# A change to a kernel

A Trainium2 kernel in raw Bass. Each change is traced through the code before it is run; then its result is given, and at the end why.

## The inputs

From the reference program:

~~~python
kernel_name = 'mk_gnn_resnorm_d4_gnn_r64_8f796e'
~~~

The reference program's inputs, by name, type and shape:

~~~text
x: float32 [100000, 32]
src: int32 [25000]
dst: int32 [25000]
edge_attr_3: float32 [25000, 3]
edge_attr_5: float32 [25000, 5]
edge_type_86: int32 [25000]
edge_weight: float32 [25000]
edge_weight1: float32 [25000, 1]
L0_gnn_W: float32 [32, 32]
L0_gnn_b: float32 [32]
L0_gnn_gamma: float32 [32]
L0_gnn_beta: float32 [32]
L1_gnn_weight: float32 [16, 32, 32]
L1_gnn_w_comp: float32 [86, 16]
L1_gnn_self_loop_weight: float32 [32, 32]
L1_gnn_A1_w: float32 [32, 32]
L1_gnn_A1_b: float32 [32]
L1_gnn_A2_w: float32 [32, 32]
L1_gnn_A2_b: float32 [32]
L1_gnn_rel_emb: float32 [86, 32]
L3_gnn_W: float32 [6, 8, 8]
~~~

## The kernel

This version passes the check below. Parts that the changes do not touch are left out, as marked.

~~~python
from contextlib import ExitStack
import concourse.bass as bass
from concourse import mybir
N, E, D = 100000, 25000, 32
BLOCKS, TILES = 4, 7
BLOCK = TILES * 32
CHUNK = BLOCKS * BLOCK
CHUNKS = -(-E // CHUNK)
PAIRS = CHUNKS // 2
PT = 2 * TILES
PAIR = 2 * CHUNK
RING = 2
ROUNDS = PAIRS // RING
# ... lines 14 to 19 left out
BASES, RELS = 16, 86
SH = 9
PLANES = 6 + SH
# ... lines 23 to 26 left out
DSTEPS = 2 * PAIRS
DSTRIDE = (N - 128 * DK) // (DSTEPS - 1)
assert (N - 128 * DK) % (DSTEPS - 1) == 0 and CHUNKS == 2 * RING * ROUNDS and LEFT * STATK == N - STATS * 128 * STATK
# ... lines 30 to 33 left out
CUR, Q1, Q2, CO, QW = 0, 32, 64, 96, 112
def at(n):
    return slice(n, n + 1) if isinstance(n, int) else bass.ds(n, 1)
def whole(t):
    return t[tuple([slice(None)] * len(t.shape))]
def build(nc, x, src, dst, attr3, attr5, etype, ew, ew1, bgb_in, w_gcn, w2, w4, wq, relc, wcat, cg, wt,
# ... lines 40 to 43 left out
    with ctx:
        def sb(name, shape, dt=fp32):
            return ctx.enter_context(nc.sbuf_tensor(name, shape, dt))
        def sem(name):
            return ctx.enter_context(nc.semaphore(name))
        Z = sb("Z", [128, PAIRS, PT, 2 * D])
        P = sb("P", [128, PAIRS, PT, D])
# ... lines 51 to 57 left out
        scal = sb("scal", [128, PLANES, PAIRS, PT])
        srcs, dsts, degree, ends, weight, home = (scal[:, k] for k in range(6))
        dinv = sb("dinv", [128, PAIRS, PT])
        dis = sb("dis", [128, PAIRS, PT])
        endinv = sb("endinv", [128, PAIRS, PT])
        minus = sb("minus", [128, PAIRS, PT])
        norm2 = sb("norm2", [128, PAIRS, PT])
        i_src = sb("i_src", [128, PAIRS, PT], i32)
        i_dst = sb("i_dst", [128, PAIRS, PT], i32)
        i_aug = sb("i_aug", [128, PAIRS, PT], i32)
        i_out = sb("i_out", [128, PAIRS, PT], i32)
        i_ptr = sb("i_ptr", [128, PAIRS, PT], i32)
        i_home = sb("i_home", [128, PAIRS, PT], i32)
        idx2 = sb("idx2", [128, RING, PT], i32)
        trow = sb("trow", [128, PAIRS, PT, 4])
# ... lines 73 to 77 left out
        left = planes[:, 3 * PLANES * BLOCK:3 * PLANES * BLOCK + 7 * PAIRS * PT].rearrange("p (k c t) -> p k c t", k=7, t=PT)
# ... lines 79 to 81 left out
        cgs = wide[0:D, 0:6 * D * SH].rearrange("p (k f n) -> p k f n", k=6, f=D)
        bs2 = wide[0:D, 6 * D * SH:7 * D * SH].rearrange("p (f n) -> p f n", n=SH)
        by_rows = wide[0:ROWS, 7 * D * SH:]
# ... lines 85 to 92 left out
        oh = wide[:, 0:PAIR].rearrange("p (h e) -> p h e", h=2)
        types = wide[:, PAIR:2 * PAIR].bitcast(i32)
        prod = wide[:, 2 * PAIR:2 * PAIR + 4 * D * BASES].rearrange("p (q k n) -> p q k n", q=2, k=2)
        wide2 = sb("wide2", [128, PAIR + PT * (QW + D)])
        stx = wide2[:, 0:2 * STATK * D].rearrange("p (q k f) -> p q k f", q=2, f=D)
        sta = wide2[:, 2 * STATK * D:2 * STATK * (D + AUG)].rearrange("p (q k f) -> p q k f", q=2, f=AUG)
        fx = wide2[:, 0:PAIR].rearrange("p (q e) -> p q e", q=2)
        pz = wide2[:, PAIR:PAIR + PT * 2 * D].rearrange("p (t f) -> p t f", f=2 * D)
        cur = wide2[:, PAIR:PAIR + 2 * PT * D].rearrange("p (q t f) -> p q t f", q=2, f=D)
        qs = wide2[:, PAIR + 2 * PT * D:PAIR + PT * (QW + D)].rearrange("p (t f) -> p t f", f=QW - D)
# ... lines 103 to 116 left out
        ob = sb("ob", [128, PT, D])
        ca = sb("ca", [128, PT, BASES])
# ... lines 119 to 132 left out
        wqs = sb("wqs", [128, QW])
        relcs = sb("relcs", [128, D + BASES])
        wcs = sb("wcs", [128, D * BASES])
        relno = sb("relno", [128, 1])
        wts = sb("wts", [32, 6, D])
        bs = sb("bs", [128, D, SH])
        bank = [ctx.enter_context(nc.psum_tensor(f"bank{i}", [128, 512], fp32)) for i in range(8)]
        G = bank[7][0:32, 0:D + 1]
# ... lines 141 to 150 left out
        staged = each("staged", "D T A R O1 O2 O3 H")
        used = each("used", "A O1 O2 O3")
        stored = each("stored", "B R O1 O2 O3")
        turned = each("turned", "B R H")
        fx_set = each("fx_set", "B R H")
        var_set = each("var_set", "B R O3 H")
        std_set = each("std_set", "B R O3 H")
        gathered = {n: [sem(f"gathered_{n}{j}") for j in range(RING)] for n in "D T A R O1 O2 O3 H".split()}
        scattered = [sem(f"scattered{j}") for j in range(RING)]
        tabled = {n: [sem(f"tabled_{n}{j}") for j in range(RING)] for n in "B R O1 O2 O3".split()}
        (copied_a, gram_set, gram_used, pz_set, bn_out, bn_used, types_in, types_read, q_set, q_out, q_used, dot_set, tanh_set,
         xb_set_r, xb_used_r, xb_set_h, xb_used_h, rows_set) = (sem(n) for n in (
             "copied_a gram_set gram_used pz_set bn_out bn_used types_in types_read q_set q_out q_used dot_set tanh_set "
             "xb_set_r xb_used_r xb_set_h xb_used_h rows_set").split())
# ... lines 165 to 173 left out
        def hold(eng, semaphore, value, passed=None):
            if isinstance(value, int):
                if value > 0:
                    eng.wait_ge(semaphore, value)
            else:
                eng.wait_ge(semaphore, value)
                if passed is not None:
                    eng.sem_inc(passed, 1)
        def last(c):
            return isinstance(c, int) and c >= PAIRS
# ... lines 184 to 187 left out
        turns = ((bank[0], bank[1]), (bank[6], bank[7]))
# ... lines 189 to 191 left out
        def _(sp):
            for t, a in ((idn, ident), (own, own_in), (bown, own_blocks), (relno, relno_in), (wg, w_gcn), (w2s, w2), (w4s, w4), (wqs, wq),
                         (relcs, relc), (wcs, wcat), (cgs, cg), (wts, wt), (bgb, bgb_in.unsqueeze(0).broadcast_to([128, 3, D]))):
# ... lines 195 to 216 left out
            def load_stat(q, n0, parts):
                rows = x[n0:n0 + parts * STATK] if isinstance(n0, int) else x[bass.ds(n0, parts * STATK)]
                sp.dma_start(stx[0:parts, q], rows.rearrange("(p k) f -> p k f", k=STATK)).then_inc(stx_in[q], 16)
            def store_stat(q, n0, parts):
                rows = aug[n0:n0 + parts * STATK] if isinstance(n0, int) else aug[bass.ds(n0, parts * STATK)]
# ... lines 222 to 236 left out
            def store_table(name, table, c, j, rows):
                hold(sp, stored[name], c + 1)
                view = table.rearrange("(c p t) f -> c p t f", p=128, t=PT)[at(c)]
                sp.dma_start(view.rearrange("c p t f -> (c p) t f"), rows).then_inc(tabled[name][j], 16)
            def dense_rows(t, k):
                n = 128 * DK
                v = t[k * DSTRIDE:k * DSTRIDE + n] if isinstance(k, int) else t[bass.ds(k * DSTRIDE, n)]
                return v.rearrange("(p k) f -> p (k f)", k=DK)
            def dense_store(k):
                hold(sp, d_set, k + 1)
                sp.dma_start(dense_rows(out, k), do_).then_inc(d_out, 16)
            def dense_load(k):
                hold(sp, d_y, k)
                sp.dma_start(dx, dense_rows(x, k)).then_inc(d_in, 16)
            def b_round(r):
                for j in range(RING):
                    c = RING * r + j
                    store_table("B", tab_b, c, j, chunk(Z, c, D))
            rounds(sp, b_round)
            def load_types(c):
                n = min(PAIR, E - c * PAIR) if isinstance(c, int) else PAIR
                row = etype[c * PAIR:c * PAIR + n] if isinstance(c, int) else etype[bass.ds(c * PAIR, n)]
                hold(sp, types_read, c)
                sp.dma_start(types[:, 0:n], row.unsqueeze(0).broadcast_to([128, n])).then_inc(types_in, 16)
            def r_round(r):
                for j in range(RING):
                    c = RING * r + j
                    if not last(c + 1):
                        load_types(c + 1)
                    store_table("R", tab_r, c, j, chunk(Z, c, D))
            load_types(0)
            rounds(sp, r_round)
            dense_load(0)
# ... lines 270 to 280 stand in the diff
                    c = RING * r + j
                    store_table("O3", tab_o3, c, j, chunk(Z, c, D))
            rounds(sp, o3_round)
            sp.wait_ge(d_out, 16 * DSTEPS)
        @block.gpsimd
        def _(pool):
            def gather(name, table, rows, c, j, width=D):
                hold(pool, staged[name], c + 1, pool_passed)
                for t in range(PT):
                    nc.gpsimd.indirect_dma_start(
                        slot[:, j, t, 0:width], None, table, bass.IndirectOffsetOnAxis(ap=idx[:, j, t:t + 1], axis=0),
                        bounds_check=rows - 1, oob_is_err=False).then_inc(gathered[name][j], 16)
                if name == "R":
                    for t in range(PT):
                        nc.gpsimd.indirect_dma_start(
                            slot[:, j, t, D:2 * D], None, table, bass.IndirectOffsetOnAxis(ap=idx2[:, j, t:t + 1], axis=0),
                            bounds_check=rows - 1, oob_is_err=False).then_inc(gathered[name][j], 16)
            def gathers(name, table, rows, width=D):
                def body(r):
                    for j in range(RING):
                        gather(name, table, rows, RING * r + j, j, width)
                rounds(pool, body)
            gathers("D", x, N)
            for q in range(2):
                pool.wait_ge(aug_out[q], 16 * ((STATS + 2 - q) // 2))
# ... lines 306 to 317 left out
            for name, prev, table in (("R", "B", tab_b), ("O1", "R", tab_r), ("O2", "O1", tab_o1), ("O3", "O2", tab_o2)):
                for q in range(2):
                    pool.wait_ge(tabled[prev][q], 16 * PAIRS // 2)
                gathers(name, table, ROWS * BLOCK)
            for q in range(2):
                pool.wait_ge(tabled["O3"][q], 16 * PAIRS // 2)
            pool.wait_ge(d_out, 16 * DSTEPS)
# ... lines 325 to 330 left out
            def h_round(r):
                for j in range(RING):
                    c = RING * r + j
                    gather("H", tab_o3, ROWS * BLOCK, c, j)
                    if not (isinstance(c, int) and c == 0):
                        scatter(c - 1, (j - 1) % RING)
            rounds(pool, h_round)
            scatter(PAIRS - 1, (PAIRS - 1) % RING)
# ... lines 339 to 341 left out
        def _(act):
# ... lines 343 to 367 left out
            def a_round(r):
                for j in range(RING):
# ... lines 370 to 372 left out
                    if not last(c + RING):
# ... lines 374 to 378 left out
            def root(name, c, n=2 * PT):
                hold(act, var_set[name], c + 1)
                nc.scalar.activation(ystd[:, 0:n], yvar[:, 0:n], ACT.Sqrt, bias=eps[:, 0:1], scale=1.0 / D).then_inc(std_set[name], 1)
            def evacuate(name, c, h, k):
                a, b = turns[h]
                hold(act, turned[name], c + 1)
                copy(fx[0:k, h, 0:512], a[0:k, :])
                copy(fx[0:k, h, 512:CHUNK], b[0:k, 0:CHUNK - 512]).then_inc(fx_set[name], 1)
            act.wait_ge(bn_set, 1)
            def fetch_b(c):
                hold(act, turned["B"], 2 * c)
                copy(pz[:, :, 0:D], chunk(Z, c, 0, D))
                copy(pz[:, :, D:], chunk(P, c, 0, D)).then_inc(pz_set, 1)
                for h in range(2):
                    hold(act, bn_out, 2 * c + h - 1)
                    evacuate("B", 2 * c + h, h, 2 * D)
            fetch_b(0)
            def b_round(r):
                for j in range(RING):
                    c = RING * r + j
                    if not last(c + 1):
                        fetch_b(c + 1)
                    root("B", c)
            rounds(act, b_round)
            act.wait_ge(stored["B"], PAIRS)
            def stage_r(c, j):
                copy(idx2[:, j, :], col(i_home, c))
                stage("R", c, j, Z, i_ptr)
            for c in range(RING):
                stage_r(c, c)
            def fetch_r(c, j):
# ... lines 410 to 417 stand in the diff
                        copy(cur[:, j, TILES * h + lo:TILES * h + hi], q[:, :, 0:D])
                        op = copy(qs[:, TILES * h + lo:TILES * h + hi], q[:, :, D:])
                    op.then_inc(q_out, 1)
                hold(act, dot_set, c + 1)
                nc.scalar.activation(att[:, 1], att[:, 0], ACT.Tanh).then_inc(tanh_set, 1)
            fetch_r(0, 0)
            def r_round(r):
                for j in range(RING):
                    c = RING * r + j
                    if not last(c + RING):
                        hold(act, turned["R"], 2 * c + 2)
                        stage_r(c + RING, j)
                    if not last(c + 1):
                        hold(act, stored["R"], c)
# ... lines 432 to 452 stand in the diff
                    stage(name, c, c, rows, i_ptr)
# ... lines 454 to 466 stand in the diff
                stage("H", c, c, Z, i_ptr)
            def fetch_h(c):
                for h in range(2):
                    hold(act, xb_set_h, TILES * (2 * c + h - 1))
                    evacuate("H", 2 * c + h, h, D)
            fetch_h(0)
            def h_round(r):
                for j in range(RING):
                    c = RING * r + j
# ... lines 476 to 484 stand in the diff
            v = nc.vector
            def settle():
                v.drain()
            v.memset(whole(bs), 0.0)
            for t, value in ((bdst, FAR), (bprev, FAR), (bnext, FAR), (bsrc, 0)):
                v.memset(t[:, :], value)
            for t, value in ((planes[:, 0:2 * PLANES * BLOCK], 0.0), (by_rows[:, 0:12 * BLOCK], 0.0), (brow, 0.0), (zer, 0.0), (ones, 1.0), (eps[:, 0:1], EPS),
                             (eps[:, 1:2], EPS * EPS), (slot, 0.0), (trow, 0.0), (sta, 0.0)):
                v.memset(whole(t), value)
            settle()
            v.memset(bprev[0:1, 0:1], -1)
            v.memset(sta[:, :, :, D:D + 1], 1.0)
            v.memset(sta[:, :, :, D + 2:D + 3], float(NOWHERE))
            settle()
            v.memset(run[:, 0:1], 0.0).then_inc(cleared, 1)
            dve.wait_ge(blocks_in, 16 * 17)
            v.tensor_tensor(bcont, bdst[:, :], bprev[:, :], ALU.is_equal)
            v.tensor_tensor(bp[:, 3], bdst[:, :], bnext[:, :], ALU.not_equal)
            v.tensor_copy(bp[:, 0], bsrc[:, :])
            v.tensor_copy(bp[:, 1], bdst[:, :])
            v.tensor_copy(bp[:, 7:10], raw3.rearrange("p (e k) -> p k e", k=3))
            v.tensor_copy(bp[:, 10:15], raw5.rearrange("p (e k) -> p k e", k=5))
            settle()
            v.tensor_tensor_scan(bsum, bcont, bp[:, 4], 0.0, ALU.mult, ALU.add)
# ... lines 509 to 522 left out
            v.tensor_copy(brow[0:1, 0, 0:ROWS], bank[6][0:1, 0:ROWS])
            v.tensor_copy(brow[0:1, 1, 0:ROWS], bank[6][0:1, 128:128 + ROWS])
            v.tensor_copy(brow[0:1, 3, 0:ROWS], bank[6][0:1, 256:256 + ROWS])
            v.tensor_copy(brow[0:1, 4, 0:ROWS], bank[6][0:1, 384:384 + ROWS])
# ... lines 527 to 532 left out
            v.tensor_copy(bcarry[:, :], bank[6][0:ROWS, 256:258])
# ... lines 534 to 539 left out
            for h in range(2):
                v.tensor_copy(scal[:, :, :, TILES * h:TILES * (h + 1)].rearrange("p k c t -> p k t c"),
                              raw.rearrange("p (k t c) -> p k t c", k=PLANES, t=TILES)[:, :, :, h:CHUNKS:2])
# ... lines 543 to 572 left out
                v.tensor_copy(idx[:, j, :], col(i_dst, c)).then_inc(staged["D"], 1)
            for c in range(RING):
                stage_d(c, c)
            def d_round(r):
                for j in range(RING):
                    c = RING * r + j
                    hold(dve, gathered["D"][j], GATHER * (r + 1))
                    v.tensor_copy(chunk(Z, c, D), slot[:, j, :, 0:D])
                    settle()
                    if not last(c + RING):
                        stage_d(c + RING, j)
            rounds(dve, d_round)
            def t_round(r):
                for j in range(RING):
                    c = RING * r + j
                    hold(dve, gathered["T"][j], GATHER * r)
                    v.tensor_copy(tslot[:, j], trow[:, at(c)].rearrange("p c t f -> p (c t) f"))
                    v.tensor_copy(idx[:, j, :], col(i_aug, c)).then_inc(staged["T"], 1)
            rounds(dve, t_round)
            for k in range(6):
                w_ = over(wts[:, k], SH)
                v.tensor_tensor(bs[0:D] if k == 0 else bs2, cgs[:, k], w_, ALU.mult)
                settle()
                if k:
                    v.tensor_tensor(bs[0:D], bs[0:D], bs2, ALU.add)
# ... lines 598 to 608 stand in the diff
                n = 2 * BLOCKS
                ends_ = through[:, c * n:(c + 1) * n] if isinstance(c, int) else through[:, bass.ds(c * n, n)]
                v.tensor_tensor_scan(run[:, 1:n + 1], ends_, blk[:, :], run[:, 0:1], ALU.mult, ALU.add)
                settle()
                for q in range(BLOCKS):
# ... lines 614 to 625 stand in the diff
            v.memset(gr, 1.0)
            settle()
            dve.wait_ge(masks_in, 16 * (2 * BLOCKS + 1))
            def a_round(r):
                for j in range(RING):
                    c = RING * r + j
                    hold(dve, gathered["A"][j], GATHER * (r + 1))
                    s = slot[:, j]
                    v.tensor_tensor(sw[:, :], col(weight, c), s[:, :, D], ALU.mult)
                    v.tensor_tensor(col(norm2, c), col(weight, c), s[:, :, D + 1], ALU.mult)
                    v.tensor_copy(col(i_ptr, c), s[:, :, D + 2])
                    v.tensor_tensor(msg2[:, :, :], chunk(Z, c, D), over(col(endinv, c)), ALU.mult)
                    settle()
                    v.tensor_tensor(msg[:, :, :], s[:, :, 0:D], over(sw[:, :]), ALU.mult)
                    settle()
                    v.tensor_tensor(msg[:, :, :], msg[:, :, :], msg2[:, :, :], ALU.add).then_inc(used["A"], 1)
                    settle()
                    sum_runs(c)
                    v.tensor_tensor(msg2[:, :, :], agg[:, :, :], over(col(dinv, c)), ALU.mult)
                    settle()
                    v.tensor_copy(chunk(P, c), msg2[:, :, :])
                    hold(dve, gram_used, c)
                    v.tensor_copy(gr[:, 0, :, 0:D], msg2[:, :, :])
                    v.tensor_copy(gr[:, 1, :, 0:D], chunk(Z, c, D))
                    v.tensor_tensor(gl[:, 0], msg2[:, :, :], over(col(ends, c)), ALU.mult)
# ... lines 651 to 657 left out
            v.tensor_scalar(st[:, 0], bank[6][:, 0:D], 1.0 / N, None, ALU.mult)
            v.tensor_tensor(vv[:, :], bank[6][0:32, 64:64 + D], wg[:, :], ALU.mult).then_inc(vv_set, 1)
            dve.wait_ge(square_done, 1)
            v.tensor_scalar(st[:, 1], bank[6][:, 128:128 + D], 1.0 / N, None, ALU.mult)
# ... lines 662 to 686 left out
            v.memset(fx[64:128], 0.0)
            settle()
            v.memset(fx[64:65], 1.0)
# ... lines 690 to 707 left out
            def b_round(r):
                for j in range(RING):
                    c = RING * r + j
                    for h in range(2):
                        hold(dve, bn_out, 2 * c + h + 1)
                        e = slice(h * PT, (h + 1) * PT)
                        v.scalar_tensor_tensor(y[:, e], bank[2 + h][:, 0:PT * D].rearrange("p (n f) -> p n f", f=D), 0.0, pairs(c)[:, e],
# ... lines 715 to 719 left out
            def basis(name, c, j, n, xb_set, xb_used):
                def view(t):
                    return prod[:, t // 2 % 2, :, 0:D * n].rearrange("p k (f n) -> p k f n", n=n)
                def times(t):
                    for t in (t, t + 1):
                        hold(dve, xb_set, PT * c + t + 1)
                        v.tensor_tensor(view(t)[:, t % 2], bank[4 + t % 2][:, 0:D * n].rearrange("p (f n) -> p f n", n=n),
                                        ca[:, t, 0:n].unsqueeze(1).broadcast_to([128, D, n]), ALU.mult).then_inc(xb_used, 1)
# ... lines 728 to 734 left out
            def one_hot(c):
                hold(dve, types_in, 16 * (c + 1))
                hold(dve, q_set, 2 * c)
                for h in range(2):
                    op = v.tensor_scalar(oh[:, h].rearrange("k (t b r) -> k b t r", b=BLOCKS, r=32),
                                         types[:, h * CHUNK:(h + 1) * CHUNK].rearrange("k (b t r) -> k b t r", b=BLOCKS, r=32),
                                         relno[:, 0:1], None, ALU.is_equal)
                op.then_inc(types_read, 1)
            def dots(c):
                hold(dve, q_out, 2 * c + 2)
                v.tensor_tensor(yq[:, 0:PT], qs[:, :, Q1 - D:Q2 - D], qs[:, :, Q2 - D:CO - D], ALU.mult)
                settle()
                v.tensor_reduce(att[:, 2], yq[:, 0:PT], AX.X, ALU.add)
                settle()
                v.tensor_scalar(att[:, 0], att[:, 2], float(D ** -0.5), 0.0, ALU.mult, ALU.max).then_inc(dot_set, 1)
            one_hot(0)
            dots(0)
            v.memset(run[:, 0:1], 0.0)
            settle()
            def r_round(r):
                for j in range(RING):
                    c = RING * r + j
                    hold(dve, tanh_set, c + 1)
                    v.tensor_tensor(ca[:, :, :], qs[:, :, CO - D:], over(att[:, 1], BASES), ALU.mult).then_inc(q_used, 1)
                    settle()
                    if not last(c + 1):
                        one_hot(c + 1)
                    basis("R", c, j, BASES, xb_set_r, xb_used_r)
                    sum_runs(c)
                    v.tensor_tensor(agg[:, :, :], agg[:, :, :], cur[:, j], ALU.add)
                    v.tensor_copy(yh[:, :, 0], chunk(Z, c, 0, D))
                    settle()
                    v.scalar_tensor_tensor(yh[:, :, 1], agg[:, :, :], 0.0, chunk(Z, c, D), ALU.max, ALU.add)
                    settle()
                    if not last(c + 1):
                        dots(c + 1)
# ... lines 771 to 812 stand in the diff
                        if name == "O1":
                            v.tensor_scalar(yq[:, 0:PT], chunk(Z, c, 0, D), 1.0 - ALPHA, 0.0, ALU.mult, ALU.max)
# ... lines 815 to 822 stand in the diff
                        if name == "O3":
                            v.tensor_scalar(msg[:, :, :], msg[:, :, :], 0.0, 1.0, ALU.max, ALU.min)
                            v.tensor_tensor(yh[:, :, 0], chunk(Z, c, 0, D), chunk(P, c), ALU.add)
                            settle()
                            v.tensor_tensor(yh[:, :, 1], chunk(Z, c, D), msg[:, :, :], ALU.add)
                            settle()
                            layer_norm(name, c, pairs(c)).then_inc(stored[name], 1)
                        else:
# ... lines 831 to 839 stand in the diff
                for j in range(RING):
                    c = RING * r + j
                    v.tensor_copy(ca[:, :, 0:SH], scal[:, 6:PLANES, at(c)].rearrange("p k c t -> p (c t) k"))
                    settle()
                    basis("H", c, j, SH, xb_set_h, xb_used_h)
                    sum_runs(c)
                    v.tensor_tensor(y[:, 0:PT], agg[:, :, :], chunk(Z, c, D), ALU.add)
                    if not (isinstance(c, int) and c < RING):
                        hold(dve, scattered[j], GATHER * r)
                    v.tensor_copy(oidx[:, j, :], col(i_out, c))
                    settle()
                    layer_norm("H", c, oslot[:, j], PT).then_inc(rows_set, 1)
                    settle()
            rounds(dve, h_round)
        @block.tensor
        def _(pe):
            t_ = nc.tensor
            pe.wait_ge(consts_in, 16 * 13)
            pe.wait_ge(cleared, 1)
            t_.matmul(G, zer[:, 0:32], zer[:, 0:D + 1], start=True, stop=False)
            pe.wait_ge(ends_scanned, 1)
            t_.transpose(bank[6][0:1, 0:ROWS], bsum[:, BLOCK - 1:BLOCK], idn[0:ROWS, 0:ROWS])
            t_.transpose(bank[6][0:1, 128:128 + ROWS], bpref[:, BLOCK - 1:BLOCK], idn[0:ROWS, 0:ROWS])
            t_.transpose(bank[6][0:1, 256:256 + ROWS], bp[:, 5, 0:1], idn[0:ROWS, 0:ROWS])
            t_.transpose(bank[6][0:1, 384:384 + ROWS], blast[:, 0:1], idn[0:ROWS, 0:ROWS]).then_inc(ends_turned, 1)
            pe.wait_ge(ends_summed, 1)
            t_.matmul(bank[6][0:ROWS, 256:257], brow[0:1, 2, 0:ROWS], ones[0:1, 0:1], start=True, stop=True)
            t_.matmul(bank[6][0:ROWS, 257:258], brow[0:1, 5, 1:ROWS + 1], ones[0:1, 0:1], start=True, stop=True).then_inc(carry_out, 1)
            def stat(k, q, parts):
                hold(pe, sta_set, k + 1)
                for i in range(STATK):
                    op = t_.matmul(G, sta[0:parts, q, i, 0:D], sta[0:parts, q, i, 0:D + 1], start=False, stop=False)
# ... lines 872 to 877 left out
            def a_round(r):
                for j in range(RING):
                    c = RING * r + j
                    hold(pe, gram_set, c + 1)
                    for q in range(2):
                        for t in range(PT):
                            end = isinstance(c, int) and c == PAIRS - 1 and q == 1 and t == PT - 1
                            op = t_.matmul(G, gl[:, q, t, :], gr[:, q, t, :], start=False, stop=end)
                    op.then_inc(gram_used, 1)
            rounds(pe, a_round)
            t_.drain().then_inc(gram_done, 1)
            pe.wait_ge(gram_read, 1)
            t_.matmul(bank[6][:, 0:D], srep[:, :], wg[:, :], start=True, stop=True)
            t_.matmul(bank[6][0:32, 64:64 + D], gram[:, 0:D], wg[:, :], start=True, stop=True).then_inc(mean_done, 1)
            pe.wait_ge(vv_set, 1)
            t_.matmul(bank[6][:, 128:128 + D], ones[0:32, :], vv[:, :], start=True, stop=True).then_inc(square_done, 1)
            def turn(name, rows, h, k):
                for t in range(TILES):
                    b = turns[h][t // 4]
                    op = t_.transpose(b[0:k, 128 * (t % 4):128 * (t % 4) + 128], rows[:, TILES * h + t, 0:k], idn[:, :])
                op.then_inc(turned[name], 1)
            pe.wait_ge(bn_set, 1)
            def b_round(r):
                for j in range(RING):
                    c = RING * r + j
                    hold(pe, pz_set, c + 1)
                    for h in range(2):
                        hold(pe, fx_set["B"], 2 * c + h - 1, pe_passed)
                        turn("B", pz, h, 2 * D)
                    for h in range(2):
                        hold(pe, fx_set["B"], 2 * c + h + 1)
                        hold(pe, bn_used, 2 * c + h - 1)
                        for t in range(TILES):
                            op = t_.matmul(bank[2 + h][:, 2 * D * t:2 * D * (t + 1)], fx[:, h, 128 * t:128 * (t + 1)], w2s[:, :],
# ... lines 912 to 950 stand in the diff
                hold(pe, d_xt, k)
                for g in range(8):
                    op = t_.transpose(bank[g // 4][:, 128 * (g % 4):128 * (g % 4 + 1)], dx[:, 128 * g:128 * (g + 1)], idn[:, :])
                op.then_inc(d_turned, 1)
                hold(pe, d_xt, k + 1)
                hold(pe, d_y, k)
                for h in range(2):
                    t_.matmul(bank[2 + h][:, :], ones[0:1, :], t16[0:1].rearrange("p n f -> p (n f)"), start=True, stop=False)
                for g in range(8):
                    op = t_.matmul(bank[2 + g // 4][:, 128 * (g % 4):128 * (g % 4 + 1)], dxt[:, 128 * g:128 * (g + 1)], w4s[:, :],
                                   start=False, stop=g % 4 == 3)
                op.then_inc(d_prod, 1)
            for first in (0, PAIRS):
                def o_round(r, first=first):
                    for j in range(RING):
                        dense(first + RING * r + j)
                rounds(pe, o_round)
            def turn_h(c, r, j, h):
                hold(pe, gathered["H"][j], GATHER * (r + 1))
                hold(pe, fx_set["H"], 2 * c + h - 1)
                turn("H", slot[:, j], h, D)
            for h in range(2):
                turn_h(0, 0, 0, h)
            def h_round(r):
                for j in range(RING):
# ... lines 976 to 983 stand in the diff
    import math
    import numpy as np
    combos = [(0, 0, 0), (0, 1, 1), (1, 0, 1), (1, 1, 0), (1, 1, 1), (2, 1, 1)]
    def coefficient(j1, m1, j2, m2, j3, m3):
        f = math.factorial
        lo, hi = max(0, j2 - j3 - m1, j1 + m2 - j3), min(j1 + j2 - j3, j1 - m1, j2 + m2)
        pref = (2 * j3 + 1) * f(j3 + j1 - j2) * f(j3 - j1 + j2) * f(j1 + j2 - j3) / f(j1 + j2 + j3 + 1)
        pref *= f(j3 + m3) * f(j3 - m3) * f(j1 - m1) * f(j1 + m1) * f(j2 - m2) * f(j2 + m2)
        return math.sqrt(pref) * sum((-1) ** v / (f(v) * f(j1 + j2 - j3 - v) * f(j1 - m1 - v) * f(j2 + m2 - v) * f(j3 - j2 + m1 + v)
                                                  * f(j3 - j1 - m2 + v)) for v in range(lo, hi + 1))
    def basis(l):
        q = np.zeros((2 * l + 1, 2 * l + 1), complex)
        for m in range(-l, 0):
            q[l + m, l - m], q[l + m, l + m] = 2 ** -0.5, -1j * 2 ** -0.5
        q[l, l] = 1
        for m in range(1, l + 1):
            q[l + m, l + m], q[l + m, l - m] = (-1) ** m * 2 ** -0.5, 1j * (-1) ** m * 2 ** -0.5
        return (-1j) ** l * q
    table = np.zeros((6, D, D, SH), np.float32)
    for n, (l1, l2, l3) in enumerate(combos):
        c = np.zeros((2 * l1 + 1, 2 * l2 + 1, 2 * l3 + 1), complex)
        for m1 in range(-l1, l1 + 1):
            for m2 in range(-l2, l2 + 1):
                if abs(m1 + m2) <= l3:
                    c[m1 + l1, m2 + l2, m1 + m2 + l3] = coefficient(l1, m1, l2, m2, l3, m1 + m2)
        c = np.einsum("ij,kl,mn,ikn->jlm", basis(l1), basis(l2), np.conj(basis(l3)).T, c).real
        c /= np.linalg.norm(c)
        for m in range(8):
            for j in range(2 * l2 + 1):
                for o in range(8):
                    for k in range(2 * l3 + 1):
                        table[n, m if l2 == 0 else 8 + 3 * m + j, o if l3 == 0 else 8 + 3 * o + k, l1 * l1:(l1 + 1) ** 2] = c[:, j, k]
    return table
def kernel(**inputs):
# ... lines 1018 to 1026 left out
    wq = np.zeros((128, QW), np.float32)
# ... lines 1028 to 1030 left out
    wq[32:64, Q2:Q2 + D] = a["L1_gnn_A2_w"].T
    wq[64, Q2:Q2 + D] = a["L1_gnn_A2_b"]
    relc, wcat = np.zeros((128, D + BASES), np.float32), np.zeros((128, D * BASES), np.float32)
    relc[0:RELS, 0:D], relc[0:RELS, D:] = a["L1_gnn_rel_emb"], a["L1_gnn_w_comp"]
    wcat[0:D] = a["L1_gnn_weight"].transpose(1, 2, 0).reshape(D, D * BASES)
# ... lines 1036 to 1038 left out
    p, c, t = np.meshgrid(np.arange(128), np.arange(PAIRS), np.arange(PT), indexing="ij")
    own = (PAIR * c + PT * p + t).astype(np.float32)
    k, t, lane = (v.reshape(-1) for v in np.meshgrid(np.arange(ROWS), np.arange(TILES), np.arange(32), indexing="ij"))
    c, partition = k // BLOCKS, 32 * (k % BLOCKS) + lane
    own_blocks = (PAIR * (c // 2) + PT * partition + TILES * (c % 2) + t).astype(np.float32).reshape(ROWS, BLOCK)
# ... lines 1044 to 1062 left out
~~~

## The check

Each version is built for the chip and then run in the instruction-level simulator with its race detector on. The run must end, and the outputs must be finite and agree with the reference within bounds. A version can fail by a data race, a semaphore race, a deadlock, NaN or inf, wrong values, a read of memory that it has not written, or a refusal by the build. The simulator fills memory that was never written with NaN and refuses most reads of bytes that still belong to an earlier tile. The race detector takes semaphore waits and drains, with what follows from them, as order. Queue order serves between TensorE's matmuls and transposes, except in the row-tile case below; on another engine it does not order a compute instruction's write after an earlier compute instruction's read, whatever the distance. It also counts as data races, when nothing orders them, two engines on one PSUM bank and 32-partition quadrant, reads included; two matmuls from different row tiles of one tiling mode into one bank and quadrant; and two Pool instructions in which different Q7 cores both read or both write the same 16 partitions, the cores being counted from each operand's start partition. A wait on an engine's compute instruction covers its earlier compute instructions. Most reads of SBUF or PSUM bytes last written under another tensor's name are refused, padding included.

## Change 1, to the kernel above

~~~diff
--- before.py
+++ after.py
@@ -270,11 +270,11 @@
             for name, table, first in (("O1", tab_o1, 0), ("O2", tab_o2, PAIRS)):
                 def o_round(r, name=name, table=table, first=first):
                     for j in range(RING):
-                        store_table(name, table, RING * r + j, j, ob[:, :, :])
                         k = first + RING * r + j
-                        dense_store(k)
                         if not (isinstance(k, int) and k == DSTEPS - 1):
                             dense_load(k + 1)
+                        store_table(name, table, RING * r + j, j, ob[:, :, :])
+                        dense_store(k)
                 rounds(sp, o_round)
             def o3_round(r):
                 for j in range(RING):
@@ -410,8 +410,8 @@
                 for h in range(2):
                     hold(act, xb_set_r, TILES * (2 * c + h - 1))
                     evacuate("R", 2 * c + h, h, 2 * D)
-                hold(act, q_used, c)
-                for h in range(2):
+                    if h == 0:
+                        hold(act, q_used, c)
                     hold(act, q_set, 2 * c + h + 1)
                     for b, lo, hi in ((bank[2], 0, 4), (bank[3], 4, TILES)):
                         q = b[:, 0:(hi - lo) * QW].rearrange("p (t w) -> p t w", w=QW)
@@ -432,21 +432,26 @@
                         fetch_r(c + 1, (j + 1) % RING)
                     root("R", c)
             rounds(act, r_round)
-            def dense(k):
+            def dense_turned(k):
                 hold(act, d_turned, k + 1)
                 hold(act, d_prod, k)
                 copy(dxt[:, 0:512], bank[0][:, :])
                 copy(dxt[:, 512:1024], bank[1][:, :]).then_inc(d_xt, 1)
+            def dense_square1(k):
                 hold(act, d_c1, k + 1)
                 nc.scalar.activation(dq, dc, ACT.Square).then_inc(d_q1, 1)
+            def dense(k, more):
                 hold(act, d_v1, k + 1)
                 nc.scalar.activation(dstd[:, :], dvar[:, :], ACT.Sqrt, bias=eps[:, 1:2], scale=(1.0 + EPS) / D).then_inc(d_s1, 1)
                 hold(act, d_x2, k + 1)
                 nc.scalar.activation(dq, dy, ACT.Relu, scale=1.0 - ALPHA).then_inc(d_relu, 1)
+                if more:
+                    dense_turned(k + 1)
                 hold(act, d_c2, k + 1)
                 nc.scalar.activation(dy, dq, ACT.Square).then_inc(d_q2, 1)
                 hold(act, d_v2, k + 1)
                 nc.scalar.activation(dstd[:, :], dvar[:, :], ACT.Sqrt, bias=eps[:, 1:2], scale=(1.0 + EPS) / D).then_inc(d_s2, 1)
+            dense_turned(0)
             for name, prev, rows in (("O1", "R", Z), ("O2", "O1", P), ("O3", "O2", P)):
                 act.wait_ge(stored[prev], PAIRS)
                 for c in range(RING):
@@ -454,13 +459,16 @@
                 def o_round(r, name=name, rows=rows):
                     for j in range(RING):
                         c = RING * r + j
+                        k = (0 if name == "O1" else PAIRS) + c
+                        if name != "O3":
+                            dense_square1(k)
                         if not last(c + RING):
                             hold(act, used[name], c + 1)
                             stage(name, c + RING, j, rows, i_ptr)
                         if name == "O3":
                             root(name, c)
                         else:
-                            dense((0 if name == "O1" else PAIRS) + c)
+                            dense(k, not (isinstance(k, int) and k == DSTEPS - 1))
                 rounds(act, o_round)
             act.wait_ge(stored["O3"], PAIRS)
             for c in range(RING):
@@ -476,9 +484,9 @@
                     if not last(c + RING):
                         hold(act, turned["H"], 2 * c + 2)
                         stage("H", c + RING, j, Z, i_ptr)
+                    root("H", c, PT)
                     if not last(c + 1):
                         fetch_h(c + 1)
-                    root("H", c, PT)
             rounds(act, h_round)
         @block.vector
         def _(dve):
@@ -598,11 +606,12 @@
                     settle()
             def flat(t):
                 return t[:, :, :].rearrange("p t f -> p (t f)")
-            def sum_runs(c):
+            def sum_in_blocks(c):
                 v.transpose(fm, flat(msg))
                 settle()
                 v.tensor_tensor_scan(fs, two(cont, c), fm, 0.0, ALU.mult, ALU.add)
                 settle()
+            def sum_over_blocks(c):
                 for q in range(BLOCKS):
                     v.tensor_copy(blk[:, q::BLOCKS], fs[32 * q:32 * q + 32, BLOCK - 1::BLOCK])
                 settle()
@@ -614,12 +623,17 @@
                     v.tensor_copy(carry[32 * q:32 * q + 32, :], run[:, q:n:BLOCKS])
                 settle()
                 v.tensor_copy(run[:, 0:1], run[:, n:n + 1])
+            def sum_out(c):
                 for h in range(2):
                     e = slice(h * BLOCK, (h + 1) * BLOCK)
                     v.scalar_tensor_tensor(fo[:, e], two(pref, c)[:, e], carry[:, h:h + 1], fs[:, e], ALU.mult, ALU.add)
                 settle()
                 v.transpose(flat(agg), fo)
                 settle()
+            def sum_runs(c):
+                sum_in_blocks(c)
+                sum_over_blocks(c)
+                sum_out(c)
             def two(t, c):
                 e = t[:, 2 * c:2 * c + 2] if isinstance(c, int) else t[:, bass.ds(2 * c, 2)]
                 return e.rearrange("p c e -> p (c e)")
@@ -771,42 +785,50 @@
                     layer_norm("R", c, pairs(c)).then_inc(stored["R"], 1)
                     settle()
             rounds(dve, r_round)
-            def dense(k):
+            def groups(t):
+                return t.rearrange("p (k f) -> p k f", f=D)
+            def dense_first(k):
                 hold(dve, d_prod, k + 1)
                 v.scalar_tensor_tensor(dy[:, 0:512], bank[2][:, :], 0.0, dx[:, 0:512], ALU.max, ALU.add)
                 v.scalar_tensor_tensor(dy[:, 512:1024], bank[3][:, :], 0.0, dx[:, 512:1024], ALU.max, ALU.add).then_inc(d_y, 1)
                 settle()
-                def groups(t):
-                    return t.rearrange("p (k f) -> p k f", f=D)
                 v.tensor_reduce(dsum[:, :], groups(dy), AX.X, ALU.add)
                 settle()
                 v.scalar_tensor_tensor(groups(dc), over(dsum[:, :]), 1.0 / D, groups(dy), ALU.mult, ALU.subtract).then_inc(d_c1, 1)
+            def dense_spread1(k):
                 hold(dve, d_q1, k + 1)
                 v.tensor_reduce(dvar[:, :], groups(dq), AX.X, ALU.add).then_inc(d_v1, 1)
+            def dense_norm1(k):
                 hold(dve, d_s1, k + 1)
                 v.reciprocal(dr[:, :], dstd[:, :])
                 settle()
                 v.scalar_tensor_tensor(groups(dy), groups(dc), -1.0, over(dr[:, :]), ALU.mult, ALU.mult).then_inc(d_x2, 1)
+            def dense_second(k):
                 hold(dve, d_relu, k + 1)
                 v.scalar_tensor_tensor(dc, dq, 1.0, dy, ALU.min, ALU.add)
                 settle()
                 v.tensor_reduce(dsum[:, :], groups(dc), AX.X, ALU.add)
                 settle()
                 v.scalar_tensor_tensor(groups(dq), over(dsum[:, :]), 1.0 / D, groups(dc), ALU.mult, ALU.subtract).then_inc(d_c2, 1)
+            def dense_spread2(k):
                 hold(dve, d_q2, k + 1)
                 v.tensor_reduce(dvar[:, :], groups(dy), AX.X, ALU.add).then_inc(d_v2, 1)
+            def dense_norm2(k):
                 hold(dve, d_s2, k + 1)
                 v.reciprocal(dr[:, :], dstd[:, :])
                 settle()
                 hold(dve, d_out, 16 * k)
                 v.scalar_tensor_tensor(groups(do_), groups(dq), -1.0, over(dr[:, :]), ALU.mult, ALU.mult).then_inc(d_set, 1)
-                settle()
             for name in ("O1", "O2", "O3"):
                 v.memset(run[:, 0:1], 0.0)
                 settle()
                 def o_round(r, name=name):
                     for j in range(RING):
                         c = RING * r + j
+                        k = (0 if name == "O1" else PAIRS) + c
+                        dense = name != "O3"
+                        if dense:
+                            dense_first(k)
                         hold(dve, gathered[name][j], GATHER * (r + 1))
                         v.tensor_tensor(msg[:, :, :], slot[:, j, :, 0:D], over(col(norm2, c)), ALU.mult).then_inc(used[name], 1)
                         v.tensor_scalar(msg2[:, :, :], chunk(Z, c, D), 1.0 - ALPHA, None, ALU.mult)
@@ -815,8 +837,18 @@
                             settle()
                             v.tensor_scalar(chunk(P, c), yq[:, 0:PT], 1.0, None, ALU.min)
                         settle()
-                        sum_runs(c)
+                        if dense:
+                            dense_spread1(k)
+                        sum_in_blocks(c)
+                        if dense:
+                            dense_norm1(k)
+                        sum_over_blocks(c)
+                        if dense:
+                            dense_second(k)
+                        sum_out(c)
                         v.tensor_tensor(agg[:, :, :], agg[:, :, :], over(col(dis, c)), ALU.mult)
+                        if dense:
+                            dense_spread2(k)
                         settle()
                         v.scalar_tensor_tensor(msg[:, :, :], agg[:, :, :], ALPHA, msg2[:, :, :], ALU.mult, ALU.add)
                         settle()
@@ -831,9 +863,8 @@
                             if not (isinstance(c, int) and c == 0):
                                 hold(dve, tabled[name][(j - 1) % RING], 16 * (r + j))
                             v.tensor_scalar(ob[:, :, :], msg[:, :, :], 0.0, 1.0, ALU.max, ALU.min).then_inc(stored[name], 1)
+                            dense_norm2(k)
                         settle()
-                        if name != "O3":
-                            dense((0 if name == "O1" else PAIRS) + c)
                 rounds(dve, o_round)
             v.memset(run[:, 0:1], 0.0)
             def h_round(r):
@@ -912,39 +943,45 @@
                                            start=True, stop=True)
                         op.then_inc(bn_out, 1)
             rounds(pe, b_round)
-            def products(name, c, h, rhs, n, xb_set, xb_used):
-                for t in range(TILES * h, TILES * (h + 1)):
-                    hold(pe, xb_used, PT * c + t - 1)
-                    t_.matmul(bank[4 + t % 2][:, 0:n], fx[:, h, 128 * (t % TILES):128 * (t % TILES + 1)], rhs,
-                              start=True, stop=True).then_inc(xb_set, 1)
+            def product(c, t, rhs, n, xb_set, xb_used):
+                hold(pe, xb_used, PT * c + t - 1)
+                t_.matmul(bank[4 + t % 2][:, 0:n], fx[:, t // TILES, 128 * (t % TILES):128 * (t % TILES + 1)], rhs,
+                          start=True, stop=True).then_inc(xb_set, 1)
             def turn_r(c, r, j, h):
                 hold(pe, gathered["R"][j], 2 * GATHER * (r + 1), pe_passed)
                 hold(pe, fx_set["R"], 2 * c + h - 1, pe_passed)
                 turn("R", slot[:, j], h, 2 * D)
-            def attend(c, h):
-                hold(pe, fx_set["R"], 2 * c + h + 1)
-                hold(pe, q_out, 2 * c + h)
-                hold(pe, types_read, c + 1)
-                for t in range(TILES):
-                    b = bank[2] if t < 4 else bank[3]
-                    o = QW * (t % 4)
-                    t_.matmul(b[:, o:o + QW], fx[:, h, 128 * t:128 * (t + 1)], wqs[:, :], start=True, stop=False)
-                    op = t_.matmul(b[:, o + Q2:o + QW], oh[:, h, 128 * t:128 * (t + 1)], relcs[:, :], start=False, stop=True)
-                op.then_inc(q_set, 1)
+            def attend(c, h, t):
+                if t == 0:
+                    hold(pe, fx_set["R"], 2 * c + h + 1)
+                    hold(pe, q_out, 2 * c + h)
+                    hold(pe, types_read, c + 1)
+                b = bank[2] if t < 4 else bank[3]
+                o = QW * (t % 4)
+                t_.matmul(b[:, o:o + QW], fx[:, h, 128 * t:128 * (t + 1)], wqs[:, :], start=True, stop=False)
+                op = t_.matmul(b[:, o + Q2:o + QW], oh[:, h, 128 * t:128 * (t + 1)], relcs[:, :], start=False, stop=True)
+                if t == TILES - 1:
+                    op.then_inc(q_set, 1)
             for h in range(2):
                 turn_r(0, 0, 0, h)
             for h in range(2):
-                attend(0, h)
+                for t in range(TILES):
+                    attend(0, h, t)
             def r_round(r):
                 for j in range(RING):
                     c = RING * r + j
-                    for h in range(2):
-                        products("R", c, h, wcs[:, :], D * BASES, xb_set_r, xb_used_r)
-                        if not last(c + 1):
-                            turn_r(c + 1, r + (j + 1) // RING, (j + 1) % RING, h)
+                    for t in range(TILES):
+                        product(c, t, wcs[:, :], D * BASES, xb_set_r, xb_used_r)
                     if not last(c + 1):
                         for h in range(2):
-                            attend(c + 1, h)
+                            turn_r(c + 1, r + (j + 1) // RING, (j + 1) % RING, h)
+                    for t in range(TILES):
+                        product(c, TILES + t, wcs[:, :], D * BASES, xb_set_r, xb_used_r)
+                        if not last(c + 1):
+                            attend(c + 1, 0, t)
+                    if not last(c + 1):
+                        for t in range(TILES):
+                            attend(c + 1, 1, t)
             rounds(pe, r_round)
             def dense(k):
                 hold(pe, d_in, 16 * (k + 1))
@@ -976,8 +1013,10 @@
                     c = RING * r + j
                     for h in range(2):
                         hold(pe, fx_set["H"], 2 * c + h + 1)
-                        products("H", c, h, bs[:, :, :].rearrange("p f n -> p (f n)"), D * SH, xb_set_h, xb_used_h)
-                        if not last(c + 1):
+                        for t in range(TILES * h, TILES * (h + 1)):
+                            product(c, t, bs[:, :, :].rearrange("p f n -> p (f n)"), D * SH, xb_set_h, xb_used_h)
+                    if not last(c + 1):
+                        for h in range(2):
                             turn_h(c + 1, r + (j + 1) // RING, (j + 1) % RING, h)
             rounds(pe, h_round)
 def coupling():
~~~

### Trace

1. Hunks in order.
 - SP `o_round`: `dense_load(k + 1)` now precedes `store_table` and `dense_store` (dx, ob, do_; d_y, d_in, stored, d_set, d_out).
 - ACT `fetch_r`: evacuation and q copies interleave per h (fx, cur, qs, banks 0-3, 6, 7; q_used, q_set, q_out).
 - ACT dense: split into `dense_turned`, `dense_square1`, `dense(k, more)`, with `dense_turned(0)` before the O loops and `dense_turned(k + 1)` inside dense (dxt, dq, dy, dstd).
 - ACT `h_round`: `root` before `fetch_h`.
 - DVE: `sum_runs` in three parts; dense in six parts laid between them (dy, dc, dq, dr, dvar, dsum).
 - PE: `product` and `attend` per t, both `turn_r` after seven products, `turn_h` after all fourteen (banks 0-7).

2. SP. CHUNK=896, CHUNKS=28, PAIRS=14, DSTEPS=28. At k=0, `dense_load(1)` waits d_y>=1. That increment is on the second DVE read of dx, and a wait covers the earlier one. PE's read of dx comes before it through d_turned, d_xt, d_prod, d_y. At k=13 of O1 it loads 14 for O2; at k=27 the guard skips. `dense_store(k)` still waits d_set k+1, and DVE waits `d_out, 16 * k` before do_ is written again. One load and one store are in flight per semaphore, so no count can be filled by another DMA.

3. Could SP block the new early load? To reach iteration k it needs stored c and d_set k, both from DVE iteration k-1. That iteration ends in `dense_norm2(k-1)`, whose waits (d_s2, d_out 16(k-1)) need earlier ACT, PE and SP work, `dense_load(k)` of SP's iteration k-1 included. No cycle.

4. `fetch_r`, fx overwrite. For c+1, h=0 the wait is `TILES * (2 * c + h - 1)`, giving 7(2c+1): products 0-6 of c done. For h=1 it is 14(c+1): all products of c. fx halves are safe. qs is written after `q_used` c+1, the DVE `ca` product, its last reader; cur has two slots and `stored["R"], c` covers the reader of c-1. att[:, 1] is also behind q_used.

5. PE in R, c=0. Products 0-6 use banks 4/5 with xb_used t-1. `turn_r(1, h)` waits fx_set 1 and 2: `evacuate` of (0,0), (0,1) done, so banks 0/1 and 6/7 are free. Product 7, then `attend(1,0,0)` waits fx_set>=3, q_out>=2, types_read>=2. Can ACT give fx_set 3 while PE stands at product 7? ACT needs stored R 0, xb_set 7 and turned 3, all already reached. types_read 2 comes from `one_hot(1)`, before DVE's basis, and needs q_set 2, reached in the prologue. Product 8 onward waits xb_used, which DVE's basis gives. `attend(1,0,6)` gives q_set 3, ACT copies, then evacuates h=1 after xb_set 14, which PE issued before `attend(1,0,6)`. `attend(1,1,0)` waits fx_set 4 and q_out 3: both follow. A middle trip c=6 has the same offsets; c=13 runs products only.

6. Prologue: `attend(0,0,*)` needs fx_set 1; ACT then copies q before evacuating h=1. `attend(0,1,0)` waits fx_set 2 and q_out 1. ACT's h=1 evacuation waits turned 2, already issued by both `turn_r(0,...)`. Closed.

7. Does interleaving break accumulation? The start=True and start=False pair stays adjacent, and products go to banks 4/5. A later start=True clears bits in bank 2 or 3 but, by the Trainium skill's PSUM page, not data; the earlier pair is complete. Index `fx[:, t // TILES, 128 * (t % TILES)...]` gives half 1, blocks 0-6 for t=7..13, the old addresses. Products of half 1 rest on the fx_set wait in `attend(c,1,0)`, which PE passed earlier.

8. `dense_turned(0)` before `act.wait_ge(stored["R"], PAIRS)`: could it overwrite something DVE still reads? d_turned 1 needs d_in 16, whose load SP issues after holding stored R 14. The DVE work of R is therefore over. PE's bank 0/1 writes follow fx_set 27, and its bank 2/3 writes follow d_xt 1, which covers ACT's last q copies.

9. `dense_turned(k+1)` sits between Relu and the d_c2 wait. It needs d_turned k+2: load k+1 (step 2), PE d_xt k+1. The dxt overwrite waits d_prod k+1. PE then waits d_y k+1 for banks 2/3. DVE needs none of this until `dense_first(k+1)`. DVE has passed d_y k+1 already, and SP reached iteration k by step 3. At k=27 `more` is false, with no PE counterpart either. Exactly 28 calls match 28 PE rounds.

10. DVE dense hazards. `dense_first(k)` writes dy: DVE's reduce in `dense_spread2(k-1)` precedes a settle; ACT's Relu read and Square write are behind d_relu and d_q2. It writes dc: ACT's Square read is behind d_q1. dsum's last reader is drained. ACT's `dense_square1(k)` writes dq after d_c1 k+1, later than `dense_norm2(k-1)`'s read of dq.

11. `dense_spread1` reads dq after d_q1; ACT's Relu overwrites dq only after d_x2, later on DVE. `dense_norm1` writes dr: last read in norm2(k-1), drained by the trailing `settle()`. Its dy write follows drained dy reads. It ends undrained, but `sum_over_blocks` settles, and d_relu follows d_x2, before `dense_second` writes dc. dq is rewritten after two drains. ACT's Square into dy waits d_c2, which follows d_relu, so ACT's own read-then-write is ordered. dvar in `dense_spread2` follows d_s1; dstd's second write follows d_v2, after the reciprocal read.

12. The removed settle at dense's end: is norm2 drained before the next iteration? The `settle()` after the if/else remains. In the sum parts, carry is settled before `sum_out`, and `sum_out` uses no local of `sum_over_blocks`. Its run copy is followed by drains. `agg` multiplication then `dense_spread2` then settle: spread2 touches only dy and dvar.

13. Do dc, dq, dy, dr share bytes with msg, fm, fs, fo, yq or msg2, now live at once? The allocation lines are left out. The printed lines show no such overlap, so nothing can be charged.

14. ob wait: DVE at c waits tabled of c-1. SP issues that store after `dense_load(c)`, which needs d_y c, given in iteration c-1. ACT: `dense_square1(k)` needs d_c1 from `dense_first(k)`, ahead of the gather wait; then used c+1 precedes spread1. No cycle. The d_s2 that norm2 waits for is issued after d_v2. For O1 to O2, ACT waits stored O1 14 only after its last Sqrt.

15. H. `root("H", c)` waits var_set c+1. DVE iteration c needs products of c, whose fx halves were set by `fetch_h(c)` earlier, and scattered of c-2. Pool's `scatter(c-2)` follows gather(c-1), staged at ACT iteration c-3. Nothing needs fetch_h(c+1). `turn_h(c+1,h)` waits fx_set 2c+1+h, reached before its products. ACT's next fetch finds xb_set_h 7(2c+1) and 14(c+1). No deadlock.

16. No fault is found. The riskiest new access is ACT's early overwrite of dxt in `dense_turned(k + 1)`, closed by `hold(act, d_prod, k)`, with the dense and sum interleave on DVE next, closed by the settles and the d_* chain. Residual doubt lies in unseen buffer aliases and the unseen `rounds`. The forecast is a pass.

Verdict before the run: it passes the check (chance of passing: 86 in 100).

### Result

The version passed the check.

## Why change 1 passed

A near version deadlocked:

~~~text
DeadlockException: Deadlock detected!
simulate(): machine quiescent with 6 timeline(s) still parked — deadlock:
  Core 0: DVE waits for ACT, ACT waits for PE, PE waits for SP, SP waits for DVE.
  The program has branches, so an instruction said to be still to come may never run.
  Core 0: DVE is stuck at I-5750 (TensorReduce, kernel.py:815): dense_q2 (Sem222) is 0 and must be >= 1. ACT I-3689 (Activation, kernel.py:451) would add 1, but comes 3 instructions after I-3685, where ACT is stuck; 11 more instructions would add to it.
[cut]
~~~

From that version to this one:

~~~diff
--- before.py
+++ after.py
@@ -271,9 +271,9 @@
                 def o_round(r, name=name, table=table, first=first):
                     for j in range(RING):
-                        store_table(name, table, RING * r + j, j, ob[:, :, :])
                         k = first + RING * r + j
-                        dense_store(k)
                         if not (isinstance(k, int) and k == DSTEPS - 1):
                             dense_load(k + 1)
+                        store_table(name, table, RING * r + j, j, ob[:, :, :])
+                        dense_store(k)
                 rounds(sp, o_round)
             def o3_round(r):
~~~

The easiest place to break was ACT's `dense_turned(k + 1)`, now ahead of the Square that gives `d_q2`. In O1 at k=0 it waits `d_turned` >= 2, so PE must transpose dx of step 1, and PE's `hold(pe, d_in, 16 * (k + 1))` asks for 32. That needs SP's `dense_load(1)`.

SP now issues this load first in its iteration. Its only wait is `hold(sp, d_y, k)` with k=1, met by `dense_first(0)`, which DVE runs before it waits on anything ACT gives late. So the load lands, PE turns, ACT copies dxt and goes on to `d_q2`, and `dense_spread2(0)` proceeds.

The near version had `store_table` and `dense_store` ahead of the load. `store_table` waits `stored["O1"]` >= 1, which DVE increments only after `dense_spread2(0)`. The message shows that ring: DVE at I-5750 with dense_q2 0 where 1 is needed, ACT at I-3685 before the Activation I-3689, PE waiting for SP, SP for DVE. The waits inside ACT, PE and SP are not printed; `d_turned`, `d_in` and `stored["O1"]` are the likely ones. The deciding rule comes from the code: each queue meets its waits in order, so the load must not stand behind a wait on work that needs it.

On a chip. No chip run of this version is shown, and a pass in the simulator leaves that open.

The trace in hindsight. The forecast was right. Steps 2, 3 and 9 together carry it: the early load needs only `d_y`, SP reaches iteration k from DVE iteration k-1, and `dense_turned(k+1)` draws on that load.

Step 9 is false in "DVE needs none of this until `dense_first(k+1)`". `dense_spread2(k)` holds `d_q2` at k+1, and ACT gives it only after `dense_turned(k + 1)`. That dependence is one link of the near version's deadlock. Step 16 consequently names the dxt overwrite as riskiest and omits the order of load and store on SP.

Step 13 rested on left-out allocation lines and step 16 left `rounds` open; the pass settles both for the simulator.

To carry over. When a software pipeline moves the next step's consumer ahead of the current step's signal on one engine, check that the queue feeding that consumer issues the next load before any wait on results that depend on the signal.
